# A change to a kernel

A Trainium2 kernel in raw Bass. Each change is traced through the code before it is run; then its result is given, and at the end why.

## The inputs

From the reference program:

~~~python
kernel_name = 'mk_decoder_postln_d2_seqx_r4_8d17c4'
~~~

The reference program's inputs, by name, type and shape:

~~~text
x: float32 [8, 256, 256]
ctx_768: float32 [8, 256, 192]
mask_BxS_bf1: bool [8, 256]
mask_BxS2_bf1: bool [8, 256]
L0_attn_in_proj_w: float32 [1024, 256]
L0_attn_conv_w: float32 [512, 1, 4]
L0_attn_conv_b: float32 [512]
L0_attn_x_proj_w: float32 [33, 512]
L0_attn_dt_proj_w: float32 [512, 1]
L0_attn_dt_proj_b: float32 [512]
L0_attn_A_log: float32 [512, 16]
L0_attn_D: float32 [512]
L0_attn_out_proj_w: float32 [256, 512]
L0_xattn_Wq: float32 [256, 512]
L0_xattn_Wk: float32 [192, 512]
L0_xattn_Wv: float32 [192, 512]
L0_xattn_Wo: float32 [512, 256]
L0_xattn_bo: float32 [256]
L0_ffn_gate_w: float32 [16, 256]
L0_ffn_w1: float32 [16, 256, 1024]
L0_ffn_w2: float32 [16, 1024, 256]
L1_attn_ln1_scale: float32 [256]
L1_attn_ln1_bias: float32 [256]
L1_attn_wq: float32 [256, 16, 16]
L1_attn_wk: float32 [256, 16, 16]
L1_attn_wv: float32 [256, 16, 16]
L1_attn_wo: float32 [16, 16, 256]
L1_attn_ln2_scale: float32 [256]
L1_attn_ln2_bias: float32 [256]
L1_attn_w1: float32 [256, 1024]
L1_attn_b1: float32 [1024]
L1_attn_w2: float32 [1024, 256]
L1_attn_b2: float32 [256]
L1_xattn_Wq: float32 [256, 128]
L1_xattn_Wk: float32 [192, 128]
L1_xattn_Wv: float32 [192, 256]
L1_xattn_W_film_in: float32 [256, 512]
L1_xattn_b_film_in: float32 [512]
L1_xattn_W_film_out: float32 [256, 512]
L1_xattn_b_film_out: float32 [512]
L1_xattn_g_norm_in: float32 [256]
L1_xattn_b_norm_in: float32 [256]
L1_xattn_g_norm_out: float32 [256]
L1_xattn_b_norm_out: float32 [256]
L1_xattn_g_ffn: float32 [256]
L1_xattn_b_ffn: float32 [256]
L1_xattn_W1: float32 [256, 1024]
L1_xattn_b1: float32 [1024]
L1_xattn_W2: float32 [1024, 256]
L1_xattn_b2: float32 [256]
L1_xattn_log_dt: float32 [256]
L1_xattn_A_re: float32 [256, 64]
L1_xattn_A_im: float32 [256, 64]
L1_xattn_C_re: float32 [256, 64]
L1_xattn_C_im: float32 [256, 64]
L1_xattn_D_skip: float32 [256]
L1_xattn_mod_gate: float32 []
L1_ffn_w_q: float32 [256, 2048]
L1_ffn_bn_gamma: float32 [2048]
L1_ffn_bn_beta: float32 [2048]
L1_ffn_keys: float32 [8, 64, 2, 128]
L1_ffn_down_embed: float32 [4096, 256]
L1_ffn_up_embed: float32 [4096, 256]
~~~

## The kernel

This version passes the check below. Parts that the changes do not touch are left out, as marked.

~~~python
from contextlib import ExitStack, contextmanager
import numpy as np
import concourse.bass as bass
from concourse import mybir
P = 128
B, S, D = 8, 256, 256
T = B * S
NT = T // P
KD = D // P
G4 = 512
F32 = mybir.dt.float32
BF16 = mybir.dt.bfloat16
# ... lines 13 to 21 left out
        self.eng, self.sem, self.n, self.base = eng, sem, 0, 0
    def link(self, ins):
        self.n += 1
        ins.then_inc(self.sem, 1)
        self.eng.wait_ge(self.sem, self.base + self.n)
# ... lines 27 to 40 left out
class Stage:
# ... lines 42 to 49 left out
    def sb(self, name, shape, dt=F32):
        return self.ctx.enter_context(self.nc.sbuf_tensor(f"{self.name}_{name}", shape, dt))
    def ps(self, name, shape, dt=F32):
        return self.ctx.enter_context(self.nc.psum_tensor(f"{self.name}_{name}", shape, dt))
    def sem(self, name):
        self.semaphores.append(self.nc.alloc_semaphore(f"{self.name}_{name}"))
        return self.semaphores[-1]
    def block(self):
        return self.nc.Block(f"{self.name}_block")
class Loads:
    def __init__(self, nc, name, pairs):
        self.pairs = list(pairs)
        self.loaded = nc.alloc_semaphore(f"{name}_in_place")
    def issue(self, sp):
        for dst, src in self.pairs:
            sp.dma_start(dst, src).then_inc(self.loaded, 16)
    def issue_one(self, sp, n):
        sp.dma_start(*self.pairs[n]).then_inc(self.loaded, 16)
    def wait(self, eng):
        eng.wait_ge(self.loaded, 16 * len(self.pairs))
class Inputs:
    def __init__(self, nc, name):
        self.nc, self.name, self.buffers, self.pairs = nc, name, ExitStack(), []
    def sb(self, name, shape, dt=F32):
        return self.buffers.enter_context(self.nc.sbuf_tensor(f"{self.name}_{name}", shape, dt, side="right"))
    def ready(self):
        self.loads = Loads(self.nc, f"{self.name}_inputs", self.pairs)
# ... lines 77 to 85 left out
    loads = [(XT[:], io["xT"].rearrange("(k p) t -> p k t", p=P)), (ident[:], io["ident"])]
    loads = Loads(nc, "first", loads + ([load_tokens(io, X)] if with_x else []))
# ... lines 88 to 100 left out
def add_bias(pe, ident, out, row):
    return pe.matmul(out, ident[0:1, ONES:ONES + P], row, start=False, stop=True)
def add_row(pool, x, row):
    return pool.tensor_tensor(x[:], x[:], row[:].rearrange("p (o d) -> p o d", o=1).to_broadcast([P, NT, D]), ALU.add)
def products(nc, name, jobs, loads, dve_only=False, ahead=(), beside=None, evictor_needs=(), follow=None, joined=()):
# ... lines 106 to 178 left out
def finish_norm(nc, name, X, XT, ident, residual, total=None, base=None, out=None, also=None, eps=EPS5,
# ... lines 180 to 183 left out
    RB, LAG = 4, 3
    with Stage(nc, name) as st:
        R = st.ps("R", [P, RB, 512])
        TP = st.ps("TP", [P, 2, 512])
# ... lines 188 to 196 left out
        turned_read = st.sem("turned_read")
# ... lines 198 to 272 left out
        self.x, self.out, self.ident = x, out, ident
# ... lines 274 to 283 left out
        ch = Chain(v, self.chain)
# ... lines 285 to 302 left out
def norm_only(nc, name, x, out, XT, ident, base=None, eps=EPS5, scale=None, bias=None, loads=None, ahead=(),
              store=None):
    with Stage(nc, name) as st:
        TP = st.ps("TP", [P, 4, 512])
# ... lines 307 to 315 left out
        turned_read = st.sem("turned_read")
# ... lines 317 to 396 left out
DI, DS, DC = 512, 16, 4
NBC = 2 * DS + 1
NCH = DI // P
# ... lines 400 to 405 left out
def stage_mamba(nc, io, X, XT, ident, KF, inputs):
    with ExitStack() as outer:
        U = outer.enter_context(nc.sbuf_tensor("mamba_U", [P, NPASS, HALF], F32))
        WO = outer.enter_context(nc.sbuf_tensor("mamba_WO", [P, NCH, D], F32))
        with Stage(nc, "mamba") as st:
# ... lines 411 to 413 left out
            CW = st.sb("CW", [P, NCH, DC])
            VEC = st.sb("VEC", [P, 4, NCH])
            AA = st.sb("AA", [P, NPASS, DS])
# ... lines 417 to 560 left out
            with Stage(nc, "scan") as s3:
                NROW = (T // G4) * DS
                NG = T // G4
                TB = G4 // P
# ... lines 565 to 570 left out
                CT = s3.sb("CT", [P, T // P, DS])
                YS = s3.sb("YS", [P, ON_ACT, DI])
                YL = s3.sb("YL", [P, 2, DI])
# ... lines 574 to 576 left out
                TP = s3.ps("TP", [P, SLOTS, DI])
# ... lines 578 to 613 left out
                with s3.block() as block:
# ... lines 615 to 680 left out
                    def _(act):
                        def decay(n):
# ... lines 683 to 686 left out
                            act.activation(later(AB[:, n % 2, :]), later(tokens(E, c, g)), ACT.Exp, scale=AA[:, 2 * c, s:s + 1],
                                           bias=AA[:, 2 * c, s:s + 1]).then_inc(decay_ready, 1)
                        def weigh(r, tb):
# ... lines 690 to 694 left out
                            act.activation(HT[:, n % 4, :], TP[:, item(r, tb) % SLOTS, :], ACT.Copy,
                                           scale=CT[:, TB * g + tb, s:s + 1]).then_inc(act_read, 1)
# ... lines 697 to 790 left out
def stage_xattn(nc, io, X, XT, ident, KF, inputs):
    with Stage(nc, "xa") as st:
# ... lines 793 to 795 left out
        with Stage(nc, "xb") as s1:
            KT = s1.sb("KT", [P, NIN, T])
            V = s1.sb("V", [P, NT, INNER])
            CT, WQ, WK, WV = inputs.CT, inputs.WQ, inputs.WK, inputs.WV
# ... lines 800 to 824 left out
def attention(nc, ident, QT, KT, V, X, BO, out_loads):
    NU = B * NIN
    SCALE = float(DH) ** -0.5
    with Stage(nc, "attn") as st:
# ... lines 829 to 831 left out
        MX = st.sb("MX", [P, NU, 4])
        SM = st.sb("SM", [P, NU, 4])
        SC = st.ps("SC", [P, 2, 4, S])
        TP = st.ps("TP", [P, 2, 2, S])
# ... lines 836 to 847 left out
        with st.block() as block:
# ... lines 849 to 889 left out
            def _(act):
                def exps(m):
# ... lines 892 to 894 left out
                    for j in range(4):
                        ins = act.activation(PR[:, m % 2, j, :], SC[:, m % 2, j, :], ACT.Exp, scale=SCALE,
                                             bias=MX[:, m, j:j + 1], accum_out=SM[:, m, j:j + 1])
# ... lines 898 to 914 left out
            def _(pool):
                HALVES = NU // NT
                out_loads.wait(pool)
                for m in range(NU):
# ... lines 919 to 923 left out
                    part = slice(m % HALVES * (D // HALVES), (m % HALVES + 1) * (D // HALVES))
# ... lines 925 to 951 left out
HC_ = CAP // 2
# ... lines 953 to 955 left out
NF = 2 * 2
# ... lines 957 to 964 left out
        self.io = io
# ... lines 966 to 972 left out
        self.loads = Loads(nc, "context", load_context(io, self.CT) + load_split(self.WK, io["L1_xattn_Wk"]) + load_split(self.WV, io["L1_xattn_Wv"]))
# ... lines 974 to 1004 left out
        self.io = io
# ... lines 1006 to 1033 left out
    def powers(self, act, out, x, func, step, bias=0.0):
# ... lines 1035 to 1059 left out
        ch = self.small = Chain(v, self.small_chain)
# ... lines 1061 to 1079 left out
        ch = self.small
# ... lines 1081 to 1103 left out
        ch = Chain(pool, self.pool_chain)
# ... lines 1105 to 1121 left out
class MoeRest(Inputs):
    def __init__(self, nc):
# ... lines 1124 to 1127 left out
        self.kernel = nc.dram_tensor("s4_kernel", (LO, HI, D), F32).ap()
# ... lines 1129 to 1141 left out
def moe_route(nc, io, X, XT, ident, TO, FROM, WT, dispatch, first_loads, tables):
    with Stage(nc, "route") as st:
# ... lines 1144 to 1149 left out
        MX = st.sb("MX", [P, NT, 8])
        MI = st.sb("MI", [P, NT, 8], U32)
        NM = st.sb("NM", [P, NT])
        EX = st.sb("EX", [P, NT, NE])
        SM = st.sb("SM", [P, NT])
# ... lines 1155 to 1272 left out
def moe_experts(nc, io, ident, dispatch, answers, kernel, tables, context, W1, W2, first_loads):
# ... lines 1274 to 1279 left out
    with Stage(nc, "experts") as st:
# ... lines 1281 to 1286 left out
        TP = st.ps("TP", [P, 512])
        HP = st.ps("HP", [P, 4, 512])
        YT = st.ps("YT", [P, 512])
        YP = st.ps("YP", [HC_, 2, D])
# ... lines 1291 to 1298 left out
        turned_read = st.sem("turned_read")
# ... lines 1300 to 1302 left out
        y_ready = st.sem("y_ready")
# ... lines 1304 to 1450 left out
LHC = LH // LC
# ... lines 1452 to 1492 left out
def combine_project(nc, name, X, X1, XT, ident, GA, ones, rest, LN, W, OUT, kernel, first_loads, loads, later):
# ... lines 1494 to 1497 left out
    WK_, KB, KF = kernel
# ... lines 1499 to 1501 left out
    with Stage(nc, name) as st:
        TP = st.ps("TP", [P, NTP, 512])
# ... lines 1504 to 1512 left out
        shift_ready = st.sem("shift_ready")
        normed = st.sem("normed")
        turned = st.sem("turned")
        turned_read = st.sem("turned_read")
# ... lines 1517 to 1538 left out
        with st.block() as block:
# ... lines 1540 to 1553 left out
            def _(v):
# ... lines 1555 to 1580 left out
                def transform(q):
                    v.wait_ge(product_ready, NUMBER["F", 0, q] + 1)
                    v.tensor_copy(KF[:, q, :].rearrange("p (m i a) -> p m a i", i=LO, a=2),
                                  bank(("F", 0, q)).rearrange("p (m a i) -> p m a i", i=LO, a=2)).then_inc(dve_read, 1)
# ... lines 1585 to 1648 left out
            def _(act):
# ... lines 1650 to 1652 left out
                def turned_out(t):
                    act.wait_ge(turned, t + 1)
                    for k in range(KD):
                        ins = act.activation(XT[:, k, t * P:(t + 1) * P], TP[:, t % NTP, k * P:(k + 1) * P], ACT.Identity,
                                             scale=LN[:, 0, k:k + 1], bias=LN[:, 1, k:k + 1])
# ... lines 1658 to 1691 left out
def stage_performer(nc, io, X, XT, ident, KF, inputs):
    with Stage(nc, "pf") as st:
        LN = st.sb("LN", [P, 4, KD])
# ... lines 1695 to 1700 left out
        mlp_loads = Loads(nc, "pfmlp", [(W1[:], io["L1_attn_w1"].rearrange("(k p) n -> p k n", p=P)), (B1[:], io["L1_attn_b1"]),
                                        (W2[:], io["L1_attn_w2"].rearrange("(k p) n -> p k n", p=P)), (B2[:], io["L1_attn_b2"])])
        with Stage(nc, "pg") as s1:
# ... lines 1704 to 1712 left out
            WK_ = s1.sb("WK_", [P, LO // LB, NF, P])
            KB = s1.sb("KB", [P, LO // LB, D])
            first_loads = Loads(nc, "pfln1", [(LN[:], io["L1_attn_ln"]), (SIDE[:], io["head_sides"])] +
                                [(w[:], io["L1_attn_" + n].rearrange("(k p) n -> p k n", p=P)) for w, n in ((WK, "wk"), (WQ, "wq"), (WV, "wv"))])
            loads = Loads(nc, "pfproj", [(WK_[:], io["dft_kernel"])] +
# ... lines 1718 to 1740 left out
def turn_tiles(nc, name, Y, YT, ident):
    with Stage(nc, name) as st:
        TP = st.ps("TP", [P, 4, 512])
        turned = st.sem("turned")
        read = st.sem("read")
        with st.block() as block:
# ... lines 1747 to 1755 left out
            def _(act):
                for t in range(NT):
                    act.wait_ge(turned, t + 1)
                    act.activation(YT[:, :, t * P:(t + 1) * P], TP[:, t % 4, 0:D].rearrange("p (k n) -> p k n", k=KD), ACT.Copy).then_inc(read, 1)
def performer_core(nc, ident, QT, KT, VA, MASK, AO):
    NU = B * LC
    HALF = LHC // 2
    with Stage(nc, "pfcore") as st:
# ... lines 1764 to 1766 left out
        SC = st.ps("SC", [P, LHC, 512])
        OP = st.ps("OP", [P, 2, 512])
        TP = st.ps("TP", [P, 2, 512])
# ... lines 1770 to 1778 left out
        with st.block() as block:
# ... lines 1780 to 1821 left out
            def _(act):
                def rest(m):
# ... lines 1824 to 1826 left out
                    act.activation(A[:, m % 2, HALF:LHC].rearrange("p h a q -> p h (a q)"), SC[:, HALF:LHC, 0:3 * P], ACT.Copy).then_inc(rest_copied, 1)
                def out_copy(m):
# ... lines 1829 to 1831 left out
                    act.activation(OS[:, m % 2, :], OP[:, m % 2, 0:S], ACT.Copy).then_inc(out_copied, 1)
# ... lines 1833 to 1845 left out
            def _(v):
                ch = Chain(v, dve_chain)
                def norm(m):
# ... lines 1849 to 1853 left out
                    ch.link(v.reciprocal(RD[:], tp[:, :, :, LD]))
                    width = LHC * PAR * LD
                    heads = AO[:, 2 * b:2 * b + 2, c // PAR * width:(c // PAR + 1) * width].rearrange("p a (h s d) -> p a h s d", h=LHC, s=PAR)
                    v.tensor_tensor(heads[:, :, :, c % PAR, :],
                                    tp[:, :, :, 0:LD], RD[:].rearrange("p a (h o) -> p a h o", o=1).to_broadcast([P, 2, LHC, LD]),
                                    ALU.mult).then_inc(normed, 1)
                for m in range(NU):
# ... lines 1861 to 1863 left out
                    v.tensor_tensor(A[:, m % 2, 0:HALF].rearrange("p h a q -> p h (a q)"), SC[:, 0:HALF, 0:3 * P],
                                    MASK[:].rearrange("p (o a) q -> p o (a q)", o=1).to_broadcast([P, HALF, 3 * P]), ALU.mult).then_inc(masked, 1)
                    if m >= 3:
                        norm(m - 3)
                for m in range(NU - 3, NU):
                    norm(m)
# ... lines 1870 to 1881 stand in the diff
        B2 = st.sb("B2", [P, D])
        LN = st.sb("LN", [P, 2, KD])
        GB = st.sb("GB", [P, 2, D])
        mlp_loads = Loads(nc, "s4mlp", [(LN[:], io["L1_xattn_ffn_ln"]), (W1, io["L1_xattn_W1"].rearrange("(k p) n -> p k n", p=P)),
                                        (B1[:], io["L1_xattn_b1"]), (W2, io["L1_xattn_W2"].rearrange("(k p) n -> p k n", p=P)),
                                        (B2[:], io["L1_xattn_b2"]), (GB[:], io["L1_xattn_norm_out"])])
        with Stage(nc, "s4c") as s0:
# ... lines 1889 to 1897 stand in the diff
            mlp(nc, "s4mlp", XT, W1, B1, HT, ACT.Gelu, mlp_loads, Z, B2, next_inputs.loads)
            finish_gram(nc, "s4end", X, Z, XT, ident, FO, next_inputs.GS, mlp_product(HT, W2), GB, mlp_loads)
    return next_inputs
def topk_inputs(nc, io):
# ... lines 1902 to 1905 left out
    x.M8 = x.sb("M8", [P, T], U8)
    x.TM8 = x.sb("TM8", [P, NT], U8)
# ... lines 1908 to 1926 stand in the diff
        MV = st.sb("MV", [P, NT, 2])
        RS = st.sb("RS", [P, NT])
        NB = st.sb("NB", [P, NT])
        SS = st.sb("SS", [P, RB, XH, S])
        WW = st.sb("WW", [P, 2, XH, S])
        DG = st.sb("DG", [P, XH, P])
        AT = st.sb("AT", [P, 2, 2, P])
# ... lines 1934 to 1941 stand in the diff
        queries_ready = st.sem("queries_ready")
        queries_read = st.sem("queries_read")
# ... lines 1944 to 1948 left out
        scores_read = st.sem("scores_read")
        masked = st.sem("masked")
        first_struck = st.sem("first_struck")
        shift_ready = st.sem("shift_ready")
# ... lines 1953 to 1955 left out
        inverse_ready = st.sem("inverse_ready")
# ... lines 1957 to 1960 left out
        turned_read = st.sem("turned_read")
        pooled = st.sem("pooled")
        pooled_read = st.sem("pooled_read")
        film_ready = st.sem("film_ready")
# ... lines 1965 to 1975 stand in the diff
            def _(pe):
                def queries(g):
                    if g >= 2:
                        pe.wait_ge(queries_read, g - 1)
# ... lines 1980 to 1989 stand in the diff
                        ins = pe.matmul(SC[:, h, 0:S], QT[r, n * P:(n + 1) * P], KT[r, b * S:(b + 1) * S], start=True, stop=True,
                                        tile_position=(h * XD, 0))
                    ins.then_inc(scores_ready, 1)
                def turn(n):
                    pe.wait_ge(probs_ready, n + 1)
                    pe.wait_ge(scale_ready, n + 1)
                    if n >= 2:
                        pe.wait_ge(pooled_read, n - 1)
                    for k in range(2):
                        for h in range(XH):
                            ins = pe.matmul(TP[:, n % 2, 0, k * P:(k + 1) * P], SS[:, n % RB, h, k * P:(k + 1) * P], DG[:, h, :],
                                            start=(h == 0), stop=(h == XH - 1))
                    ins.then_inc(turned, 1)
                def pool_context(n):
                    pe.wait_ge(turned_read, n + 1)
                    for c in range(KD):
                        for k in range(2):
                            ins = pe.matmul(TP[:, n % 2, 1, c * P:(c + 1) * P], V[:, (n // 2) * 2 + k, c * P:(c + 1) * P], AT[:, n % 2, k, :],
                                            start=(k == 0), stop=(k == 1))
                    ins.then_inc(pooled, 1)
                def film(n, i):
                    pe.wait_ge(pooled_read, n + 1)
                    if n == 0:
                        pe.wait_ge(queries_read, T // G4)
# ... lines 2014 to 2021 stand in the diff
                queries(1)
                queries(2)
                scores(1)
                queries(3)
                film_loads.wait(pe)
                for n in range(NT + 1):
# ... lines 2028 to 2032 left out
                        turn(n - 1)
                    if 2 <= n < NT:
# ... lines 2035 to 2045 stand in the diff
                    if n % 2 == 0:
                        ch.link(pool.tensor_scalar(MB[:, b % 2], M8[:, b * S:(b + 1) * S], -MASKED, MASKED, ALU.mult, ALU.add))
                    pool.wait_ge(scores_read, n + 1)
                    pool.tensor_tensor(SS[:, n % RB], SS[:, n % RB], MB[:, b % 2].rearrange("p (o q) -> p o q", o=1).to_broadcast([P, XH, S]),
                                       ALU.add).then_inc(masked, 1)
                def selected(n):
                    pool.wait_ge(exps_ready, n + 1)
                    pool.tensor_tensor(SS[:, n % RB], SS[:, n % RB], WW[:, n % 2], ALU.subtract).then_inc(probs_ready, 1)
                def film(n):
                    pool.wait_ge(applied, n + 1)
                    ch.link(pool.tensor_tensor(Z[:, n, :], Z[:, n, :], GB[:, 0, :], ALU.mult))
                    ch.link(pool.tensor_tensor(Z[:, n, :], Z[:, n, :], GB[:, 1, :], ALU.add))
# ... lines 2058 to 2063 stand in the diff
                for n in range(NT + 2):
                    if 1 <= n <= NT:
                        selected(n - 1)
                    if n >= 2:
# ... lines 2068 to 2073 stand in the diff
                    act.wait_ge(queries_ready, g + 1)
                    act.activation(QT[:, g * G4:(g + 1) * G4], FP[:, g % 2, :], ACT.Copy).then_inc(queries_read, 1)
                def scale(n):
                    act.wait_ge(scores_ready, n + 1)
                    if n >= RB:
                        act.wait_ge(turned, n - RB + 1)
# ... lines 2080 to 2089 stand in the diff
                        ins = act.activation(MJ[:, h, :], MX[:, n % 2, h, :], ACT.Exp, bias=NM[:, n % 2, h:h + 1], accum_out=SM[:, n % 2, h:h + 1])
                    ins.then_inc(sums_ready, 1)
# ... lines 2092 to 2098 stand in the diff
                    if n:
                        act.wait_ge(turned, n)
                    for h in range(XH):
                        ins = act.activation(DG[:, h, :], ident[:, 0:P], ACT.Copy, scale=SM[:, n % 2, h:h + 1])
                    ins.then_inc(scale_ready, 1)
                def apply(n):
                    if n == 0:
                        act.wait_ge(norm_ready, 1)
                    act.activation(Z[:, n, :], X[:, n, :], ACT.Identity, scale=RS[:, n:n + 1], bias=NB[:, n:n + 1]).then_inc(applied, 1)
                def film(n):
                    act.wait_ge(film_ready, 2 * n + 1)
                    if n >= 2:
                        act.wait_ge(updated, n - 1)
                    act.activation(FI[:, n % 2, 0:D], FP[:, 0, 0:D], ACT.Identity, scale=GATE[:], bias=ident[:, ONES:ONES + 1])
                    act.activation(FI[:, n % 2, D:2 * D], FP[:, 0, D:2 * D], ACT.Copy, scale=GATE[:]).then_inc(film_in_read, 1)
                def film_out(n):
                    act.wait_ge(film_ready, 2 * n + 2)
# ... lines 2116 to 2125 stand in the diff
                act.wait_ge(stats_ready, 1)
                act.activation(RS[:], MV[:, :, 1], ACT.Sqrt, bias=ident[:, EPS5:EPS5 + 1]).then_inc(std_ready, 1)
                queries(2)
                scale(1)
                queries(3)
                film_loads.wait(act)
                for n in range(NT + 2):
# ... lines 2133 to 2138 stand in the diff
                    if n >= 2:
                        film(n - 2)
                    if 1 <= n <= NT:
                        turned_out(n - 1)
                    if n + 2 < NT:
                        scale(n + 2)
# ... lines 2145 to 2151 left out
            def _(v):
# ... lines 2153 to 2160 left out
                def norm_scale():
                    v.wait_ge(stats_ready, 1)
                    v.wait_ge(std_ready, 1)
                    ch.link(v.reciprocal(RS[:], RS[:]))
# ... lines 2165 to 2175 stand in the diff
                    v.wait_ge(masked, n + 1)
                    if n >= 2:
                        v.wait_ge(probs_ready, n - 1)
                    mx, ww = MX[:, n % 2], WW[:, n % 2]
                    struck = [0, 0]
                    for r in range(LAST + 1):
                        src = ww if r else SS[:, n % RB]
                        found = [0, 0]
                        for i, pair in enumerate(PAIRS):
# ... lines 2185 to 2198 left out
                        for i, pair in enumerate(PAIRS):
# ... lines 2200 to 2207 left out
                            elif r == 0 and i:
                                ins.then_inc(first_struck, 1)
                            else:
# ... lines 2211 to 2228 stand in the diff
        shift_ready = st.sem("shift_ready")
        y_ready = st.sem("y_ready")
        y_read = st.sem("y_read")
# ... lines 2232 to 2235 left out
        turned_read = st.sem("turned_read")
        dve_chain = st.sem("dve_chain")
        pool_chain = st.sem("pool_chain")
# ... lines 2239 to 2244 stand in the diff
            def _(sp):
# ... lines 2246 to 2267 stand in the diff
                        j, t = 2 * m + a, tile_of(m, a)
                        pe.wait_ge(normed, j + 1)
                        if j >= 2:
                            pe.wait_ge(turned_read, j - 1)
# ... lines 2272 to 2282 stand in the diff
                turn(2 * NP - 2)
                turn(2 * NP - 1)
            @block.gpsimd
            def _(pool):
                ch = Chain(pool, pool_chain)
# ... lines 2288 to 2308 stand in the diff
                def std(m):
                    act.wait_ge(stats_ready, m + 1)
                    act.activation(RS[:, m], MV[:, m, :, 1], ACT.Sqrt, bias=ident[:, EPS5:EPS5 + 1]).then_inc(std_ready, 1)
                def turned_out(m):
                    for a in range(2):
                        j, t = 2 * m + a, tile_of(m, a)
                        act.wait_ge(turned, j + 1)
                        for k in range(KD):
                            ins = act.activation(XT[:, k, t * P:(t + 1) * P], TP[:, j % 2, k * P:(k + 1) * P], ACT.Identity,
                                                 scale=LN[:, 0, k:k + 1], bias=LN[:, 1, k:k + 1])
                        ins.then_inc(turned_read, 1)
                for pr in range(NP):
# ... lines 2321 to 2324 left out
                    std(2 * pr + 1)
                turned_out(2 * NP - 2)
                turned_out(2 * NP - 1)
# ... lines 2328 to 2341 stand in the diff
                    pr, h = divmod(m, 2)
                    v.wait_ge(y_ready, m + 1)
                    z = tiles(Z, pr)[:, :, h, :]
                    fo = tiles(FO, pr)[:, :, h, :]
                    v.scalar_tensor_tensor(z, fo[:, :, 0:D], 1.0, YP[:, h], ALU.add, ALU.mult).then_inc(y_read, 1)
                    v.wait_ge(y_read, m + 1)
                    v.wait_ge(shift_ready, pr + 1)
                    ch.link(v.tensor_tensor(z, z, fo[:, :, D:2 * D], ALU.add))
                    for a in range(2):
                        ins = v.bn_stats(raw[:, m, a, :], Z[:, tile_of(m, a), :])
# ... lines 2352 to 2355 left out
                def apply(m):
                    v.wait_ge(stats_ready, m + 1)
                    v.wait_ge(std_ready, m + 1)
                    ch.link(v.reciprocal(RS[:, m], RS[:, m]))
                    for a in range(2):
# ... lines 2361 to 2375 stand in the diff
HK = PH * PK
J2 = NK // 2
# ... lines 2378 to 2383 left out
def stage_peer(nc, io, X, XT, ident, KF, inputs):
    with Stage(nc, "pe") as st:
        DOWN = st.sb("DOWN", [P, KD, J2, P])
        UP = st.sb("UP", [P, J2, D])
        expert_loads = Loads(nc, "ex", [(DOWN[:], io["L1_ffn_down"]), (UP[:], io["L1_ffn_up"])])
# ... lines 2389 to 2404 left out
def finish_gram(nc, name, X, Z, XT, ident, XC, GS, residual, affine, needs):
    LATE = 4
    with Stage(nc, name) as st:
        R = st.ps("R", [P, 2, 512])
        TP = st.ps("TP", [P, 2, 512])
# ... lines 2410 to 2426 left out
        turned_read = st.sem("turned_read")
        row_ready = st.sem("row_ready")
        row_copied = st.sem("row_copied")
        ones_ready = st.sem("ones_ready")
# ... lines 2431 to 2434 left out
        with st.block() as block:
            @block.tensor
            def _(pe):
                def turn(t):
                    pe.wait_ge(normed2, t + 1)
                    if t >= 2:
                        pe.wait_ge(turned_read, t - 1)
# ... lines 2442 to 2449 left out
                def gram(t):
                    if t == 0:
                        pe.wait_ge(ones_ready, 1)
# ... lines 2453 to 2456 left out
                needs.wait(pe)
# ... lines 2458 to 2468 left out
            def _(v):
                ch = Chain(v, dve_chain)
                def total(t):
                    v.wait_ge(residual_ready, t + 1)
                    v.tensor_tensor(Z[:, t, :], R[:, t % 2, 0:D], Z[:, t, :], ALU.add).then_inc(residual_read, 1)
# ... lines 2474 to 2476 left out
                def norm(t):
# ... lines 2478 to 2480 left out
                    v.tensor_scalar(Z[:, t, :], Z[:, t, :], MV[:, 0, t, 0:1], RS[:, 0, t:t + 1], ALU.subtract, ALU.mult).then_inc(normed, 1)
# ... lines 2482 to 2486 left out
                def norm2(t):
# ... lines 2488 to 2490 left out
                    v.tensor_scalar(X[:, t, :], X[:, t, :], MV[:, 1, t, 0:1], RS[:, 1, t:t + 1], ALU.subtract, ALU.mult).then_inc(normed2, 1)
# ... lines 2492 to 2501 left out
            def _(pool):
                ch = Chain(pool, pool_chain)
                needs.wait(pool)
                pool.memset(XC[:, :, D:GW_], 1.0).then_inc(ones_ready, 1)
                for t in range(NT + 4):
                    if t < NT:
                        pool.wait_ge(normed, t + 1)
                        ch.link(pool.tensor_tensor(Z[:, t, :], Z[:, t, :], affine[:, 0, :], ALU.mult))
                        pool.tensor_tensor(Z[:, t, :], Z[:, t, :], affine[:, 1, :], ALU.add).then_inc(affine_done, 1)
                    u = t - 4
                    if u >= 0:
# ... lines 2513 to 2515 left out
                        pool.tensor_tensor(XC[:, u, 0:D], X[:, u, :], ROW[:], ALU.subtract).then_inc(centered, 1)
            @block.scalar
            def _(act):
                for t in range(NT + 4):
                    if t < NT:
                        act.wait_ge(stats_ready, t + 1)
                        act.activation(RS[:, 0, t:t + 1], MV[:, 0, t, 1:2], ACT.Sqrt, bias=ident[:, EPS5:EPS5 + 1]).then_inc(std_ready, 1)
                    if 0 <= t - 1 < NT:
                        act.wait_ge(stats2_ready, t)
                        act.activation(RS[:, 1, t - 1:t], MV[:, 1, t - 1, 1:2], ACT.Sqrt, bias=ident[:, EPS5:EPS5 + 1]).then_inc(std2_ready, 1)
# ... lines 2526 to 2537 left out
def peer_sides(nc, XT, ident, SV, IV, expert_loads, inputs):
# ... lines 2539 to 2545 left out
    with Stage(nc, "sides") as st:
# ... lines 2547 to 2561 left out
        BR = st.sb("BR", [P, NC_ * NK], BF16)
        ONE16 = st.sb("ONE16", [P, P], BF16)
        I32_ = st.sb("I32", [P, 2, TU, CG, PK], U32)
        AT = st.ps("AT", [P, 2, 512])
        WTP = st.ps("WTP", [P, CG // 2, D])
        TP = st.ps("TP", [P, KD, CK])
# ... lines 2568 to 2574 left out
        shift_ready = st.sem("shift_ready")
        keys_scaled = st.sem("keys_scaled")
        bias_ready = st.sem("bias_ready")
# ... lines 2578 to 2585 left out
        ones_ready = st.sem("ones_ready")
# ... lines 2587 to 2759 left out
def peer_experts(nc, io, X, XT, ident, SV, IV, DOWN, UP, expert_loads):
    NB = T // BLK
    UB = BLK // UNIT
    NU = NB * UB
    NP = J2 // 2
    PU = NP // UB
    TB = BLK // P
    N = TB * PH
# ... lines 2768 to 2775 left out
    with Stage(nc, "ex") as st:
# ... lines 2777 to 2787 left out
        SM = st.sb("SM", [P, N])
# ... lines 2789 to 2997 left out
FIRST_INPUTS = {stage_xattn: xattn_inputs, stage_s4d: topk_inputs, stage_peer: sides_inputs}
# ... lines 2999 to 3004 left out
def build(nc, io, out, stages=None):
    io = dict(io)
    io["topk_keys"] = nc.dram_tensor("topk_keys", (P, T), F32).ap()
    io["topk_values"] = nc.dram_tensor("topk_values", (P, NT, D), F32).ap()
    with nc.sbuf_tensor("X", [P, NT, D], F32) as X, nc.sbuf_tensor("XT", [P, KD, T], F32) as XT, \
            nc.sbuf_tensor("ident", [P, NI], F32) as ident, ExitStack() as until_peer:
        KF = until_peer.enter_context(nc.sbuf_tensor("KF", [P, NF, D], F32))
# ... lines 3012 to 3015 left out
        inputs = None
        for stage in stages:
            if stage is stage_peer:
                until_peer.close()
            if inputs is None and stage in FIRST_INPUTS:
                inputs = FIRST_INPUTS[stage](nc, io)
                issue_inputs(nc, inputs)
            inputs = stage(nc, io, X, XT, ident, KF, inputs)
# ... lines 3024 to 3034 left out
def layouts(inputs):
    a = {k: np.asarray(v) for k, v in inputs.items()}
    io = {}
# ... lines 3038 to 3086 left out
    forward = np.stack([np.cos(angle).reshape(S, 2, P), -np.sin(angle).reshape(S, 2, P)], axis=2).reshape(S, NF, P)
# ... lines 3088 to 3106 left out
    io = {name: nc.dram_tensor(f"in_{name}", a.shape, mybir.dt.from_np(a.dtype), kind="ExternalInput").ap()
          for name, a in arrays.items()}
# ... lines 3109 to 3112 left out
~~~

## The check

Each version is built for the chip and then run in the instruction-level simulator with its race detector on. The run must end, and the outputs must be finite and agree with the reference within bounds. A version can fail by a data race, a semaphore race, a deadlock, NaN or inf, wrong values, a read of memory that it has not written, or a refusal by the build. The simulator fills memory that was never written with NaN and refuses most reads of bytes that still belong to an earlier tile.

## Change 1, to the kernel above

~~~diff
--- before.py
+++ after.py
@@ -1870,12 +1870,14 @@
 XH, XD = 4, 32
 TOPK = 32
 MASKED, TAKEN = -3e38, -3.4e38
+CTR = 4
 def stage_s4d(nc, io, X, XT, ident, KF, inputs):
     with Stage(nc, "s4") as st:
         Z = st.sb("Z", [P, NT, D])
         FO = st.sb("FO", [P, NT, 2 * D])
         CW = st.sb("CW", [P, 2 * KD * HID])
-        CTT = CW[:].rearrange("p (k t) -> p k t", k=KD)
+        CTT = CW[:, 0:CTR * KD * P].rearrange("p (k t) -> p k t", k=KD)
+        XS = CW[:, CTR * KD * P:].rearrange("p (b q d) -> p b q d", q=NF, d=D)
         W1 = CW[:, 0:KD * HID].rearrange("p (k n) -> p k n", k=KD)
         W2 = CW[:, KD * HID:2 * KD * HID].rearrange("p (c d) -> p c d", c=NHID)
         B1 = st.sb("B1", [P, 1, NHID])
@@ -1889,9 +1891,12 @@
             DFT = s0.sb("DFT", [P, 2, NF, P])
             INV = s0.sb("INV", [P, NF, 2, P])
             SK = s0.sb("SK", [P, D])
+            YF2 = s0.sb("YF", [P, NF // 2, 2, 2, D])
+            pairs_in_XT = XT[:].rearrange("p f (r c b d) -> p r f c b d", r=2, c=2, b=2)
+            YF = [pairs_in_XT[:, 0], pairs_in_XT[:, 1], YF2[:]]
             conv_loads = Loads(nc, "cv", [(DFT[:], io["dft"]), (INV[:], io["dft_inverse"]), (SK[:], io["L1_xattn_D_skip"])])
-            topk_attention(nc, io, X, XT, ident, CTT, Z, FO, conv_loads, inputs)
-            s4d_convolve(nc, DFT, INV, SK, KF, X, Z, FO, XT, ident, LN, conv_loads, mlp_loads)
+            topk_attention(nc, io, X, XT, ident, CTT, XS, Z, FO, DFT, SK, KF, YF, conv_loads, inputs)
+            s4d_convolve(nc, DFT, INV, KF, YF, X, Z, FO, XT, ident, LN, mlp_loads)
         with Stage(nc, "s6") as s1:
             HT = s1.sb("HT", [P, NHID, T])
             next_inputs = sides_inputs(nc, io)
@@ -1908,19 +1913,23 @@
     x.pairs = [(x.WQ[:], io["L1_xattn_Wq"].rearrange("(k p) n -> p k n", p=P)), (x.KT[:], io["topk_keys"]), (x.V[:], io["topk_values"]),
                (x.M8[:], io["vision_mask"]), (x.TM8[:], io["text_mask"])]
     return x.ready()
-def topk_attention(nc, io, X, XT, ident, CTT, Z, FO, conv_loads, inputs):
-    RB = 3
+def topk_attention(nc, io, X, XT, ident, CTT, XS, Z, FO, DFT, SK, KF, YF, conv_loads, inputs):
+    RB, XB = 3, 3
+    DFT_LAG, PROD_LAG, SKIP_AT = 3, 5, 2
     with Stage(nc, "tk") as st:
         QT = st.sb("QT", [P, T])
         MB = st.sb("MB", [P, 2, S])
         WI = st.sb("WI", [P, 2, KD, 2 * D])
-        BI = st.sb("BI", [1, 2, 2 * D])
+        PA = st.sb("PA", [P, 2, NF // 2, D])
+        BI = PA[0:1].rearrange("p a f d -> p (a f d)").rearrange("p (n d) -> p n d", n=2)
+        BR = st.sb("BR", [3 * 32, 2, 2 * D], BF16)
+        ONE3 = st.sb("ONE3", [3 * 32, P], BF16)
         GB = st.sb("GB", [P, 2, D])
         GATE = st.sb("GATE", [P, 1])
         film_pairs = [(GATE[:], io["L1_xattn_gate"]), (GB[:], io["L1_xattn_norm_in"])]
         for n, name in enumerate(("in", "out")):
-            film_pairs += [(WI[:, n], io["L1_xattn_W_film_" + name].rearrange("(k p) n -> p k n", p=P)),
-                           (BI[:, n, :], io["L1_xattn_b_film_" + name])]
+            film_pairs += [(WI[:, n], io["L1_xattn_W_film_" + name].rearrange("(k p) n -> p k n", p=P))]
+        bias_loads = Loads(nc, "film_bias", [(BI[:, n, :], io["L1_xattn_b_film_" + name]) for n, name in enumerate(("in", "out"))])
         film_loads = Loads(nc, "film", film_pairs)
         WQ, KT, V, M8, TM8 = inputs.WQ, inputs.KT, inputs.V, inputs.M8, inputs.TM8
         raw = st.sb("raw", [P, NT, 6])
@@ -1934,8 +1943,11 @@
         MX = st.sb("MX", [P, 2, XH, TOPK])
         MJ = st.sb("MJ", [P, XH, TOPK])
         NM = st.sb("NM", [P, 2, XH])
+        NMT = st.sb("NMT", [P, 2, XH])
+        OUT = st.sb("OUT", [P, NT])
         SM = st.sb("SM", [P, 2, XH])
         FI = st.sb("FI", [P, 2, 2 * D])
+        HB = XS[0:1, 0].rearrange("p q d -> p (q d)").bitcast(BF16).rearrange("p (r n d) -> p r n d", r=2, n=2)
         SC = st.ps("SC", [P, XH, 512])
         TP = st.ps("TP", [P, 2, 2, D])
         FP = st.ps("FP", [P, 2, 2 * D])
@@ -1965,11 +1977,20 @@
         film_in_read = st.sem("film_in_read")
         film_out_read = st.sem("film_out_read")
         updated = st.sem("updated")
+        spectrum_ready = st.sem("spectrum_ready")
+        spectrum_read = st.sem("spectrum_read")
+        multiplied = st.sem("multiplied")
+        ones_ready = st.sem("ones_ready")
+        bias_ready = st.sem("bias_ready")
+        text_ready = st.sem("text_ready")
         pool_chain = st.sem("pool_chain")
         dve_chain = st.sem("dve_chain")
+        def half_at(n, lag):
+            return n - lag if 0 <= n - lag < 2 * (B - 2) else None
         with st.block() as block:
             @block.sync
             def _(sp):
+                bias_loads.issue(sp)
                 film_loads.issue(sp)
                 conv_loads.issue(sp)
             @block.tensor
@@ -1980,10 +2001,22 @@
                     for k in range(KD):
                         ins = pe.matmul(FP[:, g % 2, :], WQ[:, k, :], XT[:, k, g * G4:(g + 1) * G4], start=(k == 0), stop=(k == KD - 1))
                     ins.then_inc(queries_ready, 1)
+                def transform(i):
+                    b, ft = divmod(i, 2)
+                    if i == 0:
+                        conv_loads.wait(pe)
+                    pe.wait_ge(updated, 2 * b + 2)
+                    pe.wait_ge(scores_read, min(NT, i + DFT_LAG + 3))
+                    for q in (2 * ft, 2 * ft + 1):
+                        for h in range(2):
+                            ins = pe.matmul(SC[:, q, S:S + D], DFT[:, h, q, :], Z[:, 2 * b + h, :], start=(h == 0), stop=(h == 1))
+                    ins.then_inc(spectrum_ready, 1)
                 def scores(n):
                     pe.wait_ge(queries_read, n // 4 + 1)
                     if n:
                         pe.wait_ge(scores_read, n)
+                    if half_at(n - 3, DFT_LAG) is not None:
+                        pe.wait_ge(spectrum_read, half_at(n - 3, DFT_LAG) + 1)
                     b = n // 2
                     for h in range(XH):
                         r = slice(h * XD, (h + 1) * XD)
@@ -2014,8 +2047,10 @@
                     else:
                         pe.wait_ge(film_out_read if i else film_in_read, n)
                     for k in range(KD):
-                        pe.matmul(FP[:, i, :], CTT[:, k, n * P:(n + 1) * P], WI[:, i, k, :], start=(k == 0), stop=False)
-                    add_bias(pe, ident, FP[:, i, :], BI[:, i, :]).then_inc(film_ready, 1)
+                        pe.matmul(FP[:, i, :], CTT[:, k, n % CTR * P:(n % CTR + 1) * P], WI[:, i, k, :], start=(k == 0), stop=False)
+                    if n == 0 and i == 0:
+                        pe.wait_ge(bias_ready, 1)
+                    pe.matmul(FP[:, i, :], ONE3[:], BR[:, i, :], start=False, stop=True).then_inc(film_ready, 1)
                 inputs.loads.wait(pe)
                 queries(0)
                 scores(0)
@@ -2035,11 +2070,18 @@
                         film(n - 2, 1)
                     if n:
                         pool_context(n - 1)
+                        if half_at(n, DFT_LAG) is not None:
+                            transform(half_at(n, DFT_LAG))
                         film(n - 1, 0)
                 film(NT - 1, 1)
             @block.gpsimd
             def _(pool):
                 ch = Chain(pool, pool_chain)
+                ch.link(pool.memset(BR[:], 0.0))
+                ch.link(pool.memset(ONE3[:], 0.0))
+                for r in range(3):
+                    ch.link(pool.memset(ONE3[32 * r:32 * r + 1], 1.0))
+                pool.sem_inc(ones_ready, 1)
                 inputs.loads.wait(pool)
                 def mask(n):
                     b = n // 2
@@ -2058,6 +2100,21 @@
                     pool.wait_ge(film_in_read, n + 1)
                     ch.link(pool.tensor_tensor(Z[:, n, :], Z[:, n, :], FI[:, n % 2, 0:D], ALU.mult))
                     pool.tensor_tensor(Z[:, n, :], Z[:, n, :], FI[:, n % 2, D:2 * D], ALU.add).then_inc(updated, 1)
+                def spectra(x):
+                    return x.rearrange("p (f c) d -> p f c d", c=2)
+                def skip():
+                    conv_loads.wait(pool)
+                    real = spectra(KF[:])[:, :, 0, :]
+                    ch.link(pool.tensor_tensor(real, real, SK[:].rearrange("p (o d) -> p o d", o=1).to_broadcast([P, NF // 2, D]), ALU.add))
+                def multiply(i):
+                    b, part = divmod(i, 2)
+                    pool.wait_ge(spectrum_read, 2 * b + 2)
+                    x, k = spectra(XS[:, b % XB]), spectra(KF[:])
+                    y = YF[b // 2][:, :, part, b % 2, :]
+                    pool.tensor_tensor(PA[:, 0], x[:, :, 0, :], k[:, :, part, :], ALU.mult)
+                    ch.link(pool.tensor_tensor(PA[:, 1], x[:, :, 1, :], k[:, :, 1 - part, :], ALU.mult))
+                    ch.link(pool.tensor_tensor(y, PA[:, 0], PA[:, 1], ALU.add if part else ALU.subtract))
+                    pool.sem_inc(multiplied, 1)
                 mask(0)
                 mask(1)
                 film_loads.wait(pool)
@@ -2068,6 +2125,10 @@
                         film(n - 2)
                     if n + 2 < NT:
                         mask(n + 2)
+                    if n == SKIP_AT:
+                        skip()
+                    if half_at(n, PROD_LAG) is not None:
+                        multiply(half_at(n, PROD_LAG))
             @block.scalar
             def _(act):
                 def queries(g):
@@ -2080,10 +2141,13 @@
                     act.activation(SS[:, n % RB], SC[:, :, 0:S], ACT.Copy, scale=float(XD) ** -0.5).then_inc(scores_read, 1)
                 def exp_all(n):
                     act.wait_ge(first_struck, n + 1)
-                    act.activation(NM[:, n % 2, :], MX[:, n % 2, :, 0], ACT.Copy, scale=-1.0).then_inc(shift_ready, 1)
+                    if n == 0:
+                        act.wait_ge(text_ready, 1)
+                    act.activation(NM[:, n % 2, :], MX[:, n % 2, :, 0], ACT.Copy, scale=-1.0)
+                    act.activation(NMT[:, n % 2, :], MX[:, n % 2, :, 0], ACT.Identity, scale=-1.0, bias=OUT[:, n:n + 1]).then_inc(shift_ready, 1)
                     act.wait_ge(shift_ready, n + 1)
                     for h in range(XH):
-                        act.activation(SS[:, n % RB, h, :], SS[:, n % RB, h, :], ACT.Exp, bias=NM[:, n % 2, h:h + 1])
+                        act.activation(SS[:, n % RB, h, :], SS[:, n % RB, h, :], ACT.Exp, bias=NMT[:, n % 2, h:h + 1])
                 def sums(n):
                     act.wait_ge(found_ready, n + 1)
                     for h in range(XH):
@@ -2092,7 +2156,7 @@
                 def exp_left(n):
                     act.wait_ge(struck_ready, n + 1)
                     for h in range(XH):
-                        ins = act.activation(WW[:, n % 2, h, :], WW[:, n % 2, h, :], ACT.Exp, bias=NM[:, n % 2, h:h + 1])
+                        ins = act.activation(WW[:, n % 2, h, :], WW[:, n % 2, h, :], ACT.Exp, bias=NMT[:, n % 2, h:h + 1])
                     ins.then_inc(exps_ready, 1)
                 def diagonal(n):
                     act.wait_ge(inverse_ready, n + 1)
@@ -2116,10 +2180,16 @@
                     act.activation(FO[:, n, :], FP[:, 1, :], ACT.Copy, scale=GATE[:]).then_inc(film_out_read, 1)
                 def turned_out(n):
                     act.wait_ge(turned, n + 1)
-                    act.activation(AT[:, n % 2], TP[:, n % 2, 0, :].rearrange("p (k q) -> p k q", k=2), ACT.Copy).then_inc(turned_read, 1)
+                    act.activation(AT[:, n % 2], TP[:, n % 2, 0, :].rearrange("p (k q) -> p k q", k=2), ACT.Copy, scale=1.0 / XH).then_inc(turned_read, 1)
                 def pooled_out(n):
                     act.wait_ge(pooled, n + 1)
-                    act.activation(CTT[:, :, n * P:(n + 1) * P], TP[:, n % 2, 1, :].rearrange("p (c q) -> p c q", c=KD), ACT.Copy).then_inc(pooled_read, 1)
+                    act.activation(CTT[:, :, n % CTR * P:(n % CTR + 1) * P], TP[:, n % 2, 1, :].rearrange("p (c q) -> p c q", c=KD), ACT.Copy).then_inc(pooled_read, 1)
+                def spectrum_out(i):
+                    b, ft = divmod(i, 2)
+                    act.wait_ge(spectrum_ready, i + 1)
+                    if b >= XB:
+                        act.wait_ge(multiplied, 2 * (b - XB) + 2)
+                    act.activation(XS[:, b % XB, 2 * ft:2 * ft + 2, :], SC[:, 2 * ft:2 * ft + 2, S:S + D], ACT.Copy).then_inc(spectrum_read, 1)
                 queries(0)
                 scale(0)
                 queries(1)
@@ -2133,6 +2203,8 @@
                     if 1 <= n <= NT:
                         exp_left(n - 1)
                         diagonal(n - 1)
+                    if half_at(n - 1, DFT_LAG) is not None:
+                        spectrum_out(half_at(n - 1, DFT_LAG))
                     if n < NT:
                         exp_all(n)
                         apply(n)
@@ -2165,11 +2237,21 @@
                     v.scalar_tensor_tensor(NB[:], MV[:, :, 0], -1.0, RS[:], ALU.mult, ALU.mult).then_inc(norm_ready, 1)
                 def inverse(n):
                     v.wait_ge(sums_ready, n + 1)
-                    ch.link(v.reciprocal(SM[:, n % 2, :], SM[:, n % 2, :]))
-                    v.scalar_tensor_tensor(SM[:, n % 2, :], SM[:, n % 2, :], 1.0 / XH, TM8[:, n:n + 1].to_broadcast([P, XH]),
-                                           ALU.mult, ALU.mult).then_inc(inverse_ready, 1)
+                    v.reciprocal(SM[:, n % 2, :], SM[:, n % 2, :]).then_inc(inverse_ready, 1)
+                def bias_rows():
+                    bias_loads.wait(v)
+                    v.wait_ge(ones_ready, 1)
+                    ch.link(v.tensor_copy(HB[:, 0], BI))
+                    ch.link(v.tensor_tensor(BI, BI, HB[:, 0], ALU.subtract))
+                    ch.link(v.tensor_copy(HB[:, 1], BI))
+                    ch.link(v.tensor_tensor(BI, BI, HB[:, 1], ALU.subtract))
+                    v.tensor_copy(BR[0:1], HB[:, 0])
+                    v.tensor_copy(BR[32:33], HB[:, 1])
+                    v.tensor_copy(BR[64:65], BI).then_inc(bias_ready, 1)
                 inputs.loads.wait(v)
                 norm_stats()
+                v.tensor_scalar(OUT[:], TM8[:], -MASKED, MASKED, ALU.mult, ALU.add).then_inc(text_ready, 1)
+                bias_rows()
                 PAIRS = ((0, 1), (2, 3))
                 LAST = TOPK // 8 - 1
                 for n in range(NT):
@@ -2211,18 +2293,17 @@
                                 struck[i] = ch.mark(ins)
                 inverse(NT - 1)
     inputs.free()
-def s4d_convolve(nc, DFT, INV, SK, KF, X, Z, FO, XT, ident, LN, loads, next_loads):
+def s4d_convolve(nc, DFT, INV, KF, YF, X, Z, FO, XT, ident, LN, next_loads):
     NP = B // 2
     with Stage(nc, "cv") as st:
         MM = st.sb("MM", [P, 2, 4, 2, D])
-        YF = st.sb("YF", [P, 2, NF, 2, D])
+        YL = st.sb("YL", [P, NF // 2, 2, 2, D])
         raw = st.sb("raw", [P, 2 * NP, 2, 6])
         MV = st.sb("MV", [P, 2 * NP, 2, 2])
         RS = st.sb("RS", [P, 2 * NP, 2])
         XF = st.ps("XF", [P, NF, 2, D])
         YP = st.ps("YP", [P, 2, 2, D])
         TP = st.ps("TP", [P, 2, 512])
-        skip_ready = st.sem("skip_ready")
         xf_ready = st.sem("xf_ready")
         prod_ready = st.sem("prod_ready")
         prod_used = st.sem("prod_used")
@@ -2239,6 +2320,8 @@
         with st.block() as block:
             def tiles(buf, pr):
                 return buf[:, 4 * pr:4 * pr + 4, :].rearrange("p (b h) d -> p b h d", h=2)
+            def pair_of(pr):
+                return YF[pr] if pr < NP - 1 else YL[:]
             def tile_of(m, a):
                 return m // 2 * 4 + 2 * a + m % 2
             @block.sync
@@ -2246,22 +2329,20 @@
                 next_loads.issue(sp)
             @block.tensor
             def _(pe):
-                loads.wait(pe)
                 def forward(pr):
                     for ft in range(2):
                         for q in (2 * ft, 2 * ft + 1):
-                            if pr:
-                                pe.wait_ge(prod_ready, 2 * (pr - 1) + ft + 1)
                             for h in range(2):
                                 ins = pe.matmul(XF[:, q], DFT[:, h, q, :], tiles(Z, pr)[:, :, h, :], start=(h == 0), stop=(h == 1))
                         ins.then_inc(xf_ready, 1)
                 def inverse(pr):
-                    pe.wait_ge(prod_used, 2 * (pr + 1))
+                    if pr == NP - 1:
+                        pe.wait_ge(prod_used, 2)
                     for h in range(2):
                         if pr:
                             pe.wait_ge(y_read, 2 * (pr - 1) + h + 1)
                         for q in range(NF):
-                            ins = pe.matmul(YP[:, h], INV[:, q, h, :], YF[:, pr % 2, q], start=(q == 0), stop=(q == NF - 1))
+                            ins = pe.matmul(YP[:, h], INV[:, q, h, :], pair_of(pr)[:, q // 2, q % 2], start=(q == 0), stop=(q == NF - 1))
                         ins.then_inc(y_ready, 1)
                 def turn(m):
                     for a in range(2):
@@ -2272,11 +2353,10 @@
                         for k in range(KD):
                             ins = pe.transpose(TP[:, j % 2, k * P:(k + 1) * P], FO[:, t, k * P:(k + 1) * P], ident[:, 0:P])
                         ins.then_inc(turned, 1)
-                forward(0)
                 for pr in range(NP):
-                    if pr + 1 < NP:
-                        forward(pr + 1)
                     inverse(pr)
+                    if pr == 0:
+                        forward(NP - 1)
                     if pr:
                         turn(2 * pr - 2)
                         turn(2 * pr - 1)
@@ -2288,21 +2368,14 @@
                 def shift(pr):
                     part = FO[:, 4 * pr:4 * pr + 4, D:2 * D]
                     pool.tensor_tensor(part, part, X[:, 4 * pr:4 * pr + 4, :], ALU.add).then_inc(shift_ready, 1)
-                loads.wait(pool)
-                real = KF[:].rearrange("p (f c) d -> p f c d", c=2)[:, :, 0, :]
-                pool.tensor_tensor(real, real, SK[:].rearrange("p (o d) -> p o d", o=1).to_broadcast([P, NF // 2, D]),
-                                   ALU.add).then_inc(skip_ready, 1)
                 shift(0)
-                for pr in range(NP):
-                    if pr >= 2:
-                        pool.wait_ge(y_ready, 2 * (pr - 1))
-                    for ft in range(2):
-                        n = 2 * pr + ft
-                        pool.wait_ge(prod_ready, n + 1)
-                        ch.link(pool.tensor_tensor(YF[:, pr % 2, 2 * ft], MM[:, n % 2, 0], MM[:, n % 2, 1], ALU.subtract))
-                        pool.tensor_tensor(YF[:, pr % 2, 2 * ft + 1], MM[:, n % 2, 2], MM[:, n % 2, 3], ALU.add).then_inc(prod_used, 1)
-                    if pr + 1 < NP:
-                        shift(pr + 1)
+                shift(1)
+                for ft in range(2):
+                    pool.wait_ge(prod_ready, ft + 1)
+                    ch.link(pool.tensor_tensor(YL[:, ft, 0], MM[:, ft, 0], MM[:, ft, 1], ALU.subtract))
+                    pool.tensor_tensor(YL[:, ft, 1], MM[:, ft, 2], MM[:, ft, 3], ALU.add).then_inc(prod_used, 1)
+                shift(2)
+                shift(3)
             @block.scalar
             def _(act):
                 next_loads.wait(act)
@@ -2328,14 +2401,11 @@
             @block.vector
             def _(v):
                 ch = Chain(v, dve_chain)
-                def multiply(pr):
+                def multiply():
                     for ft in range(2):
-                        n = 2 * pr + ft
-                        v.wait_ge(xf_ready, n + 1)
-                        if n >= 2:
-                            v.wait_ge(prod_used, n - 1)
+                        v.wait_ge(xf_ready, ft + 1)
                         for i, (x, k) in enumerate(((0, 0), (1, 1), (0, 1), (1, 0))):
-                            ins = v.tensor_tensor(MM[:, n % 2, i], XF[:, 2 * ft + x],
+                            ins = v.tensor_tensor(MM[:, ft, i], XF[:, 2 * ft + x],
                                                   KF[:, 2 * ft + k:2 * ft + k + 1, :].to_broadcast([P, 2, D]), ALU.mult)
                         ins.then_inc(prod_ready, 1)
                 def film(m):
@@ -2361,15 +2431,13 @@
                         t = tile_of(m, a)
                         v.tensor_scalar(FO[:, t, 0:D], Z[:, t, :], MV[:, m, a, 0:1], RS[:, m, a:a + 1],
                                         ALU.subtract, ALU.mult).then_inc(normed, 1)
-                v.wait_ge(skip_ready, 1)
-                multiply(0)
                 for pr in range(NP):
-                    if pr + 1 < NP:
-                        multiply(pr + 1)
                     for m in (2 * pr, 2 * pr + 1):
                         film(m)
                         if m:
                             apply(m - 1)
+                        if m == 1:
+                            multiply()
                 apply(2 * NP - 1)
 PH, PK, NK = 8, 8, 64
 NC_ = 2 * PH
~~~

### Trace

1. Hunks in order.
- stage_s4d: CTT shrinks to a four-slot ring in CW, XS takes the rest, YF2 is new, and YF[0] and YF[1] alias XT.
- topk tiles: PA (BI aliases its partition 0), BR and ONE3 in bf16, NMT, OUT, and HB aliasing XS slot 0. Six semaphores are added.
- PE: `transform` writes SC columns S:S+D; `scores` gains a wait; `film` reads the ring and adds the bias through ONE3 and BR.
- Pool: memsets, `skip`, `multiply`. ACT: NMT, the 1/XH scale, `spectrum_out`. DVE: OUT, `bias_rows`, a shorter `inverse`.
- s4d_convolve: only the last pair is transformed; the skip and load waits go.

2. Shapes. The old CTT covered all of CW with KD*T = 4096 words. The ring takes 4*2*128 = 1024, leaving 3072 = 3 slots of NF*D = 1024, which is XB. HB is 1024 words seen as 2048 bf16, 2*2*512. BI is 2*2*256 = 2*512. XT's 2048 columns split as 2*2*2*256. All agree.

3. Space is close, so bytes per partition.
- X 16384, XT 16384, KF 4096, ident about 1.1 KB: about 37900.
- s4: Z 16384, FO 32768, CW 16384, B1 32, B2 1024, LN 16, GB 2048 = 68656.
- s4c: DFT 4096, INV 4096, SK 1024, YF2 8192 = 17408.
- tk: QT 8192, MB 2048, WI 8192, PA 4096, BR 2048, ONE3 256, GB 2048, SS 12288, WW 8192, DG 2048, AT 2048, MX 1024, MJ 512, FI 4096, small ones about 800 = about 57900.
- Inputs: WQ 1024, KT 8192, V 16384, M8 2048, TM8 16 = 27664.

The total is about 209500. The Trainium skill's SBUF page gives about 208 KiB usable. It fits by some 3.3 KB; NI and lines 3012-3015 are left out. In cv, YF2 plus YL equals the old YF's 16 KiB.

4. Does `transform` collide with scores in SC's banks? It waits `scores_read, min(NT, i + DFT_LAG + 3)`. At PE trip n, i = n-3, so the value is n+3: scores through n+2 are read, as the ACT loop's `scale(n + 2)` suggests. PE's own call of scores is left out, but the constant matches scores(n+2) at trip n. The next score, m = n+3, waits `half_at(m - 3, 3) + 1`, the transform just issued. Tail: trip 14 has i = 11 on banks 2 and 3; their last spectrum reader, i = 9, was waited by scores(15). ACT may still read banks 0 and 1 for i = 10, which are different banks. `start` clears the bank's written-bits, but the scores there were already read, and no accumulation group is open.

5. Can the new waits make a cycle? Take n = 5. transform(2) needs `updated` 4, pool film(3), which follows selected(4) and ACT film(3). ACT's film(3) and exp_left(4) come in ACT trip 5 without needing transform(2); PE film(3,0) was trip 4. ACT spectrum_out(1) in trip 5 needs transform(1), PE trip 4. The wait `scores_read` 8 needs scale(7) late in ACT trip 5; before it stands turned_out(4), whose turn(4) PE issues before transform(2). scores(7) waits spectrum_read 2, ACT trip 5, which depends on exp_left(4) and diagonal(4), not on scores(7). No cycle.

First trip: n = 3, i = 0 needs film(1), pool trip 3. Last: i = 11 at PE trip 14, ACT trip 15, pool trip 16, all inside their ranges.

6. XS reuse. spectrum_out for b = 3 waits multiplied 2; for b = 5, multiplied 6, meaning both parts of b = 2. Pool trip p runs multiply(p-5) and needs spectrum_read through index p-4 at most, an ACT trip p item. Safe both ways.

7. Is HB in XS slot 0 still read when spectrum_out(0) writes it? PE film(0,0) waits bias_ready before transform(0), and ACT waits spectrum_ready. bias_ready sits on the last of three DVE copies; the PSUM page calls the VectorE queue strict FIFO. PA likewise: Pool's first product follows spectrum_read, so it follows the BI reads.

8. BR and ONE3: Pool's memsets are chained before `pool.sem_inc(ones_ready, 1)`, and `bias_rows` waits for that. Rows 0, 32 and 64 carry three bf16 pieces whose sum restores the fp32 bias; the other rows are zero. K = 96 from partition 0 into fp32 PSUM is legal. The Trainium skill does not say how `sem_inc` or `bitcast` are built.

9. Pool arithmetic: part 0 is x0*k0 - x1*k1, part 1 is x0*k1 + x1*k0, the same as before. PA[:, 0] carries no link. The link on the second product covers the first. `skip` is at trip 2, the first product at trip 5.

10. The CTT ring: pooled_out(n) overwrites slot n-4 after `pooled` n+1, and PE issued film(n-4, 1) before pool_context(n). Closed by PE's program order.

11. YF in XT. Pool writes only after queries(3), issued before any transform. In cv, turned_out writes XT columns t*P. Tiles 0 to 7 fall on YF[0], 8 to 15 on YF[1]. turn(0) is issued at pr = 1 after inverse(1), which is the last reader of either, and ACT waits `turned`.

12. Text mask. OUT is 0 or -3e38. With TM8 = 0, NMT is about -3e38, and a masked score or TAKEN plus it overflows to -inf inside the activation. Does an inf reach memory? The ScalarE page gives exp(-Inf) = 0, so on the chip 0 is stored and SS - WW = 0. A fully masked row gives NMT = 0 and exp(-3e38) = 0. SM uses the unmasked NM, so the reciprocal is finite. 1/XH moved to AT once. `text_ready` covers OUT.

13. Convolve: the removed conv_loads wait was already passed by PE and Pool in the previous block. DVE does film(0), film(1), apply(0), multiply(); forward(3) follows inverse(0) on PE. Pool gives shift(0) and shift(1) before it needs prod_ready, and shift(2) comes after the products while film(4) is the first to want it. inverse(3) waits prod_used 2. No reuse of XF or MM remains.

14. No fault was found. The riskiest access is `SC[:, q, S:S + D]` beside the scores' banks, closed by the scores_read and spectrum_read waits; the narrow space margin and unseen helper calls are the remaining doubt. The forecast is a pass.

Verdict before the run: it passes the check (chance of passing: 82 in 100).

### Result

The version passed the check. It also gave the right result on a Trainium2 chip.

## Why change 1 passed

A near version failed with a data race:

~~~text
RaceCondition: Serialization hazard (Pool instruction with Q7 core 0 writing SBUF partitions 32-47 then Pool instruction with Q7 core 2 writing SBUF partitions 32-47): the earlier instruction is Pool instruction #283 and engine Pool is only synchronized with Pool instructions through #281 when the current instruction issues; two Q7 cores both reading, or both writing, the same 16 SBUF partitions at the same time can corrupt data and hang the Pool engine (seen on trn2 hardware). Make the Pool engine wait for the earlier instruction's completion before it issues the current one.
Earlier instruction:
[cut]
~~~

From that version to this one:

~~~diff
--- before.py
+++ after.py
@@ -2078,9 +2078,9 @@
             def _(pool):
                 ch = Chain(pool, pool_chain)
-                pool.memset(BR[:], 0.0)
+                ch.link(pool.memset(BR[:], 0.0))
                 ch.link(pool.memset(ONE3[:], 0.0))
                 for r in range(3):
-                    ins = pool.memset(ONE3[32 * r:32 * r + 1], 1.0)
-                ins.then_inc(ones_ready, 1)
+                    ch.link(pool.memset(ONE3[32 * r:32 * r + 1], 1.0))
+                pool.sem_inc(ones_ready, 1)
                 inputs.loads.wait(pool)
                 def mask(n):
~~~

The easiest place to break is the Pool preamble. `BR` and `ONE3` are cleared from partition 0; then `pool.memset(ONE3[32 * r:32 * r + 1], 1.0)` writes one row at starts 0, 32 and 64. In a Pool compute instruction the Q7 cores count from the operand's start partition, so core 0 serves partition 32 there, while core 2 serves it in an instruction starting at 0. The message states the hazard; the GPSIMD page adds that consecutive Pool instructions are no barrier between cores.

The near version left the three row memsets unlinked; `then_inc(ones_ready, 1)` on the last one does not stall Pool. Its message has core 0, then core 2, writing partitions 32-47, with Pool synchronized through #281 while the earlier is #283. That fits `ONE3` as #281 and the row at 32 as #283. The later is likely the `MB` write in `mask(0)`; the message does not name it.

Here `ch.link` increments the chain semaphore and waits after each memset, so each is complete before the next issues. Those waits also make the bare `pool.sem_inc(ones_ready, 1)` a sound signal: a sequencer increment alone is no completion signal, by the PSUM page. The added link on `BR` is not what the message asks for, since both clears start at 0 and the link on `ONE3` already followed it.

The trace in hindsight. The forecast was right.

Step 8 met the deciding lines: it saw that the memsets are chained before `ones_ready`, but only as protection for DVE. It did not ask what partition starts 0, 32 and 64 do between Q7 cores. Step 14 put the greatest risk in SC instead; steps 4 to 6 do close that.

The space sum in step 3 recounts to about 209500, and the simulator and chip passes settle the narrow margin and the unseen `sem_inc` and `bitcast`. Step 3 rested on left-out lines for NI and lines 3012-3015, and steps 4 and 5 took PE's call of `scores(n + 2)` from the ACT loop.

To carry over. When a change adds Pool instructions that start at a partition other than 0, count the Q7 cores from each start and check that Pool waits for completion before another instruction gives the same 16 partitions to a different core, both reading or both writing them; an increment meant for another engine does not do this.
